# A change to a kernel

A Trainium2 kernel in raw Bass. Each change is traced through the code before it is run; then its result is given, and at the end why.

## The inputs

From the reference program:

~~~python
kernel_name = 'mk_vit_tower_d4_tok_img512_r4_fbfe20'
~~~

The reference program's inputs, by name, type and shape:

~~~text
x: float32 [64, 3, 96, 96]
L0_tok_w: float32 [128, 768]
L0_tok_b: float32 [128]
L0_attn_w_qkv: float32 [384, 128]
L0_attn_w_proj: float32 [128, 128]
L0_attn_b_proj: float32 [128]
L0_attn_ln_gamma: float32 [128]
L0_attn_ln_beta: float32 [128]
L0_ffn_rw: float32 [7, 128]
L0_ffn_rb: float32 [7]
L0_ffn_w1: float32 [8, 128, 512]
L0_ffn_b1: float32 [8, 512]
L0_ffn_w2: float32 [8, 512, 128]
L0_ffn_b2: float32 [8, 128]
L1_attn_W_in: float32 [128, 772]
L1_attn_conv_w: float32 [512, 4]
L1_attn_conv_b: float32 [512]
L1_attn_dt_bias: float32 [4]
L1_attn_A_log: float32 [4]
L1_attn_D_skip: float32 [4]
L1_attn_gnorm_w: float32 [256]
L1_attn_W_out: float32 [256, 128]
L1_attn_n1_g: float32 [128]
L1_attn_n1_b: float32 [128]
L1_attn_ffn_w1: float32 [128, 512]
L1_attn_ffn_b1: float32 [512]
L1_attn_ffn_w2: float32 [512, 128]
L1_attn_ffn_b2: float32 [128]
L1_attn_n3_g: float32 [128]
L1_attn_n3_b: float32 [128]
L1_ffn_Wr: float32 [128, 8]
L1_ffn_br: float32 [8]
L1_ffn_W1: float32 [8, 128, 512]
L1_ffn_b1: float32 [8, 512]
L1_ffn_W2: float32 [8, 512, 128]
L1_ffn_b2: float32 [8, 128]
L2_attn_WQ: float32 [8, 128, 64]
L2_attn_WV: float32 [8, 128, 64]
L2_attn_WU: float32 [512, 128]
L2_ffn_Wg: float32 [128, 8]
L2_ffn_W1: float32 [8, 128, 256]
L2_ffn_b1: float32 [8, 256]
L2_ffn_W2: float32 [8, 256, 128]
L2_ffn_b2: float32 [8, 128]
L3_attn_wq: float32 [8, 64, 16]
L3_attn_wk: float32 [8, 64, 16]
L3_attn_wv: float32 [8, 64, 16]
L3_attn_wo: float32 [128, 512]
L3_attn_gamma: float32 [128]
L3_attn_beta: float32 [128]
L3_ffn_r_w1: float32 [128, 32]
L3_ffn_r_b1: float32 [32]
L3_ffn_r_w2: float32 [32, 3]
L3_ffn_r_b2: float32 [3]
L3_ffn_wq0: float32 [128, 128]
L3_ffn_wk0: float32 [128, 128]
L3_ffn_wv0: float32 [128, 128]
L3_ffn_wo0: float32 [128, 128]
L3_ffn_wq1: float32 [128, 128]
L3_ffn_wk1: float32 [128, 64]
L3_ffn_wv1: float32 [128, 64]
L3_ffn_wo1: float32 [128, 128]
L3_ffn_wq2: float32 [128, 128]
L3_ffn_wk2: float32 [128, 16]
L3_ffn_wv2: float32 [128, 16]
L3_ffn_wo2: float32 [128, 128]
~~~

## The kernel

This version passes the check below. Parts that the changes do not touch are left out, as marked.

~~~python
from contextlib import ExitStack, contextmanager
import numpy as np
import concourse.bass as bass
from concourse import mybir
F32 = mybir.dt.float32
BF16 = mybir.dt.bfloat16
F32R = mybir.dt.float32r
ALU = mybir.AluOpType
ACT = mybir.ActivationFunctionType
AX = mybir.AxisListType.X
BATCH = 64
S = 36
D = 128
PATCH_K = 3 * 16 * 16
KC = PATCH_K // 128
TB = 3
P = TB * S
G = -(-BATCH // TB)
NH = 8
HD = 16
SLOT = 32
QUAD = 4
CHUNKS = [(c, min(QUAD, G - c)) for c in range(0, G, QUAD)]
NT = BATCH * S // 128
BLOCKS = [(t, min(4, NT - t)) for t in range(0, NT, 4)]
# ... lines 26 to 28 left out
    first = (depth + 2) // 2 * 2 + count % 2
# ... lines 30 to 38 left out
def at_least(eng, sem, value):
    if not isinstance(value, int) or value > 0:
        eng.wait_ge(sem, value)
# ... lines 42 to 44 left out
    for _ in range(n):
        pe.matmul(psum[:, 0:256], m.ident, m.const[:, 0:256], start=True, stop=True, skip_group_check=True)
class Weights:
    def __init__(self, wv, scale, wqk=None, wo=None, own=None, factors=None):
        self.wqk, self.wv, self.wo, self.scale, self.own, self.factors = wqk, wv, wo, scale, own, factors
        self.fold = factors is not None
# ... lines 51 to 54 left out
        def sem(name):
            made.append((again or ctx).enter_context(nc.semaphore(f"{prefix}_{name}")))
            return made[-1]
# ... lines 58 to 64 left out
def patch_phase(nc, m, io):
    with ExitStack() as ctx:
        sem = ctx.enter_context(semaphores(nc, "tok"))
        first_half = [sem(f"first_half{c}") for c in range(len(CHUNKS))]
        second_half = [sem(f"second_half{c}") for c in range(len(CHUNKS))]
        c_loaded, w_loaded, b_loaded = sem("c_loaded"), sem("w_loaded"), sem("b_loaded")
# ... lines 71 to 73 left out
        turned = sem("turned")
# ... lines 75 to 101 left out
            def turn(n):
                c, k = CHUNKS[n]
                pe.wait_ge(biased, n + 1)
                at_least(pe, h_ready, n - 1)
                for g in range(k):
                    mm = pe.transpose(m.bank[2 + n % 2][0:P, g * D:(g + 1) * D],
                                      hT[:, n % 2, g * P:(g + 1) * P], m.ident[:, :])
                mm.then_inc(turned, 1)
# ... lines 110 to 115 left out
        def _(act):
# ... lines 117 to 122 left out
            act.wait_ge(b_loaded, 16)
            for n, (c, k) in enumerate(CHUNKS):
                act.wait_ge(proj_psum, n + 1)
                at_least(act, turned, n - 1)
                act.activation(hT[:, n % 2, 0:k * P], m.bank[n % 2][:, 0:k * P], ACT.Identity,
                               bias=m.col("tok_b")).then_inc(biased, 1)
            act.wait_ge(rows_loaded, 32)
            act.activation(m.bconst[:, :], bload[:, :], ACT.Copy)
        @block.vector
        def _(dve):
            for n, (c, k) in enumerate(CHUNKS):
# ... lines 134 to 139 stand in the diff
    spare = row >= hd + TB
    used = hd + TB if spare else hd
    tiles = NH // heads_tile
# ... lines 143 to 147 left out
    with ExitStack() as ctx:
        sem = ctx.enter_context(semaphores(nc, name))
        sb = lambda s, shape, dt=F32: ctx.enter_context(nc.sbuf_tensor(f"{name}_{s}", shape, dt))
# ... lines 151 to 154 left out
        xn_ready = sem("xn_ready")
        xt_psum = sem("xt_psum")
# ... lines 157 to 160 left out
        v_ready = sem("v_ready")
        s_psum = sem("s_psum")
        max_ready = sem("max_ready")
        shift_ready = sem("shift_ready")
# ... lines 165 to 171 left out
        y_psum = sem("y_psum")
        y_done = sem("y_done")
# ... lines 174 to 213 left out
            h_done = sem("h_done")
# ... lines 215 to 219 left out
        xbank, obank, ptbank, sbank = m.bank[0], m.bank[2], m.bank[3], m.quad_bank
# ... lines 221 to 433 left out
        def _(dve):
# ... lines 435 to 457 left out
            def step(t, par):
# ... lines 459 to 511 left out
                if post_norm and live(t, 5):
                    g = t - 5
                    dve.wait_ge(y_done, g + 1)
                    dve.bn_stats(bnb[:, q, :], yt[:, q, :]).then_inc(post_stats, 1)
                    dve.drain()
                    dve.bn_aggr(mvb[:, q, :], bnb[:, q, :]).then_inc(post_stats, 1)
                if live(t, 4):
# ... lines 519 to 522 left out
                    dve.wait_ge(o_read, g + 1)
                    at_least(dve, y_psum, g)
# ... lines 525 to 534 stand in the diff
        sb = lambda s, shape, dt=F32: ctx.enter_context(nc.sbuf_tensor(f"{name}_{s}", shape, dt))
        w_loaded, wo_loaded, w_high, w_split = sem("w_loaded"), sem("wo_loaded"), sem("w_high"), sem("w_split")
        mask_psum, mask_ready = sem("mask_psum"), sem("mask_ready")
        x_stats, x_steps, x_rstd = sem("x_stats"), sem("x_steps"), sem("x_rstd")
        c_normed, c_psum, c_high, c_split = sem("c_normed"), sem("c_psum"), sem("c_high"), sem("c_split")
        xn_ready, xt_psum, xt_high, xt_split = sem("xn_ready"), sem("xt_psum"), sem("xt_high"), sem("xt_split")
        proj_psum, even_ready, odd_ready = sem("proj_psum"), sem("even_ready"), sem("odd_ready")
        s_psum, shift_ready, exps, rec_ready, normed = sem("s_psum"), sem("shift_ready"), sem("exps"), sem("rec_ready"), sem("normed")
        pt_psum, pt_ready, v_psum, v_ready = sem("pt_psum"), sem("pt_ready"), sem("v_psum"), sem("v_ready")
        o_psum, o_done, y_psum, y_done = sem("o_psum"), sem("o_done"), sem("y_psum"), sem("y_done")
# ... lines 545 to 548 left out
        x_bn, x_mv = sb("x_bn", [P, G, 6]), sb("x_mv", [P, G, 2])
        x_scale, x_shift = sb("x_scale", [P, G]), sb("x_shift", [P, G])
        xn = sb("xn", [P, 2, D])
        xp = sb("xp", [128, 2, 2, W], F32R)
# ... lines 553 to 558 left out
        xbank, pbank, obank, ptbank, sbank = m.bank[0], m.bank[1], m.bank[2], m.bank[3], m.quad_bank
        group = lambda t, k: t - k if 0 <= t - k < G else None
        place = lambda g: slice(g % 4 * P, (g % 4 + 1) * P)
# ... lines 562 to 572 stand in the diff
                pool.wait_ge(x_rstd, g // 4 + 1)
                at_least(pool, xt_psum, g - 9)
                pool.tensor_scalar(xn[:, g % 2, :], m.H[:, g * D:(g + 1) * D], x_scale[:, g:g + 1], x_shift[:, g:g + 1],
                                   ALU.mult, ALU.add).then_inc(xn_ready, 1)
            def scale_shift(n):
# ... lines 578 to 580 left out
                pool.wait_ge(x_stats, n + 1)
                pool.tensor_tensor(r, col(1), m.eps[0:P, :].broadcast_to([P, k]), ALU.add).then_inc(x_steps, 1)
                pool.wait_ge(x_steps, n * 3 + 1)
                pool.tensor_tensor(r, r, m.mhalf[0:P, :].broadcast_to([P, k]), ALU.pow).then_inc(x_steps, 1)
                pool.tensor_tensor(b, col(0), m.minus[0:P, :].broadcast_to([P, k]), ALU.mult).then_inc(x_steps, 1)
                pool.wait_ge(x_steps, n * 3 + 3)
                pool.tensor_tensor(b, b, r, ALU.mult).then_inc(x_rstd, 1)
            for n in range(3):
                scale_shift(n)
            normalise(8)
            scale_shift(3)
            for t in range(last):
                if t + 9 < G:
# ... lines 594 to 599 stand in the diff
                c, k = CHUNKS[s]
                pe.wait_ge(c_normed, s + 1)
                for g in range(k):
                    mm = pe.transpose((obank, ptbank)[s][:, g * P:(g + 1) * P], m.XN[:, (c + g) * D:(c + g + 1) * D], m.ident[0:P, 0:P])
                mm.then_inc(c_psum, 1)
            def project(s, n):
# ... lines 606 to 608 left out
                else:
                    pe.wait_ge(xt_split, 4 * (s - 2) + CHUNKS[s][1])
# ... lines 611 to 634 left out
            pe.matmul(xbank[0:P, 0:P], m.img[0:TB, :], m.not_img[0:TB, 0:P], start=True, stop=True).then_inc(mask_psum, 1)
# ... lines 636 to 638 left out
            pe.wait_ge(w_split, 1)
# ... lines 640 to 644 left out
            pe.wait_ge(wo_loaded, 16)
            pe.wait_ge(mask_ready, 1)
            for t in range(last):
                if (g := group(t, 0)) is not None:
                    scores(g, 0)
                if t + 8 < G:
# ... lines 651 to 656 stand in the diff
                    scores(g, 1)
                if (g := group(t, 2)) is not None:
                    pe.wait_ge(o_done, g + 1)
                    if t + 8 < G:
                        pe.wait_ge(xt_split, t + 1)
# ... lines 662 to 670 stand in the diff
                    project(t // 4 + 1, 2 * (t % 4))
                if (g := group(t, 0)) is not None:
                    if t >= 2:
                        pe.wait_ge(y_done, t - 1)
                    else:
                        pe.wait_ge(xt_split, t + 1)
# ... lines 677 to 681 left out
                if (g := group(t, 1)) is not None:
                    at_least(pe, o_done, g)
                    pe.wait_ge(pt_ready, 2 * g + 2)
                    pe.wait_ge(v_ready, g + 1)
                    for tile in range(tiles):
                        for b in range(2):
                            n = 4 * (tile // 2) + 2 * b + tile % 2
# ... lines 689 to 694 stand in the diff
                c, k = CHUNKS[s]
                act.wait_ge(x_rstd, s + 1)
                for g in range(c, c + k):
                    ins = act.activation(m.XN[:, g * D:(g + 1) * D], m.H[:, g * D:(g + 1) * D], ACT.Identity,
                                         scale=x_scale[:, g:g + 1], bias=x_shift[:, g:g + 1])
                ins.then_inc(c_normed, 1)
            def chunk_high(s):
                act.wait_ge(c_psum, s + 1)
                act.activation(xp[:, 0, s, :], (obank, ptbank)[s][:, 0:W], ACT.Copy).then_inc(c_high, 1)
# ... lines 704 to 723 left out
            act.activation(wp[:, 0, :], wqk[:, 0, :], ACT.Copy).then_inc(w_high, 1)
# ... lines 725 to 732 left out
            for t in range(last):
                if t + 8 < G:
                    g = t + 8
# ... lines 736 to 741 stand in the diff
                    exponentials(g, 0)
                if (g := group(t, 1)) is not None:
                    turned(g, 1)
                if t // 4 + 1 < nb:
                    even(t // 4 + 1, 2 * (t % 4))
                if (g := group(t, 0)) is not None:
                    act.wait_ge(v_psum, g + 1)
# ... lines 749 to 754 stand in the diff
                c, k = CHUNKS[s]
                for g in range(c, c + k):
                    dve.bn_stats(x_bn[:, g, :], m.H[:, g * D:(g + 1) * D])
                dve.drain()
                for g in range(c, c + k):
                    ins = dve.bn_aggr(x_mv[:, g, :], x_bn[:, g, :])
                ins.then_inc(x_stats, 1)
            def chunk_low(s):
                dve.wait_ge(c_high, s + 1)
                dve.tensor_tensor(xp[:, 1, s, :], (obank, ptbank)[s][:, 0:W], xp[:, 0, s, :], ALU.subtract).then_inc(c_split, 1)
# ... lines 765 to 778 left out
            def divide(g, half):
                here = slice(4 * half, 4 * half + 4)
                dve.wait_ge(exps, 2 * g + half + 1)
                dve.reciprocal(rec[:, g % 2, here], total[:, g % 2, here]).then_inc(rec_ready, 1)
                dve.wait_ge(rec_ready, 2 * g + half + 1)
                dve.tensor_tensor(E[:, g % 2, here, :], E[:, g % 2, here, :], rec[:, g % 2, here].unsqueeze(2).broadcast_to([P, 4, P]),
                                  ALU.mult).then_inc(normed, 1)
# ... lines 786 to 789 left out
            dve.wait_ge(w_high, 1)
            dve.tensor_tensor(wp[:, 1, :], wqk[:, 0, :], wp[:, 0, :], ALU.subtract).then_inc(w_split, 1)
# ... lines 792 to 798 left out
            odd(0, 7)
            dve.wait_ge(mask_ready, 1)
# ... lines 801 to 829 stand in the diff
            dve.bn_stats(bn6[:, g, :], src[:, g * D:(g + 1) * D])
        dve.drain()
        for g in range(c, c + k):
            ins = dve.bn_aggr(mv[:, g, :], bn6[:, g, :])
        ins.then_inc(done, 1)
def inverse_deviations(pool, m, mv, rstd, stats_ready, var_eps, rstd_ready):
    for n, (c, k) in enumerate(CHUNKS):
        pool.wait_ge(stats_ready, n + 1)
        r = rstd[:, c:c + k]
        pool.tensor_tensor(r, mv[:, c:c + k, 1:2].rearrange("p g c -> p (g c)"), m.eps[0:P, :].broadcast_to([P, k]), ALU.add).then_inc(var_eps, 1)
        pool.wait_ge(var_eps, n + 1)
        pool.tensor_tensor(r, r, m.mhalf[0:P, :].broadcast_to([P, k]), ALU.pow).then_inc(rstd_ready, 1)
def prepare_phase(nc, m, name, router=None, bias=None, means=False, tiled=False, rows=None, raw_rows=None):
    width, count = (128, NT) if tiled else (P, G)
    with ExitStack() as ctx:
        sem = ctx.enter_context(semaphores(nc, name, m.kept))
        sb = lambda s, shape, dt=F32: ctx.enter_context(nc.sbuf_tensor(f"{name}_{s}", shape, dt))
# ... lines 847 to 850 left out
        xn_ready = sem("xn_ready")
        xt_psum = sem("xt_psum")
        xt_ready = sem("xt_ready")
        lg_psum = sem("lg_psum")
# ... lines 855 to 859 left out
        wr = sb("wr", [128, 8]) if router is not None else None
# ... lines 861 to 890 left out
            def route(n):
                c, k = CHUNKS[n]
                pe.wait_ge(xt_ready, n + 1)
                for t in range(c * P // width, min((c + k) * P // width, count)):
                    mm = pe.matmul(m.bank[2][0:width, t * 8:(t + 1) * 8], m.XT[:, t * width:(t + 1) * width], wr[:, :], start=True, stop=True)
                return mm
# ... lines 897 to 947 left out
def first_best(dve, m, then, dst, src, tmp, top, shape):
# ... lines 949 to 953 left out
    then(dve.tensor_tensor(dst, tmp, top.unsqueeze(2).broadcast_to(shape), ALU.is_equal))
def tree_gates(m, sem, sb):
    own, sig = sem("gate_chain"), sem("gate_sigmoid")
# ... lines 957 to 963 stand in the diff
        dve.wait_ge(sig, 1)
        then(dve.tensor_scalar(left[:, :, :], right[:, :, :], -1.0, 1.0, ALU.mult, ALU.add))
        gate = m.GATE[:, :].rearrange("p (g e) -> p g e", e=8)
        for i in range(2):
            up = (left, right)[i][:, :, 0:1]
# ... lines 969 to 973 left out
def best_gates(m, sem, sb, best):
    own, own2, exped, shifted = sem("gate_start"), sem("gate_chain"), sem("gate_exped"), sem("gate_shifted")
    top, tot = sb("top", [128, NT]), sb("tot", [128, NT])
    pr, one, two, tmp = (sb(s, [128, NT, 8]) for s in ("pr", "one", "two", "tmp"))
    shape = [128, NT, 8]
    gate = m.GATE[:, :].rearrange("p (g e) -> p g e", e=8)
    wide = lambda x: x[:, :].unsqueeze(2).broadcast_to(shape)
    def first(dve):
# ... lines 982 to 988 stand in the diff
        then = chained(dve, own2)
# ... lines 990 to 1000 left out
        else:
            then(dve.scalar_tensor_tensor(out=two[:, :, :], in0=one[:, :, :], scalar=-2.0, in1=pr[:, :, :], op0=ALU.mult, op1=ALU.add))
            first_best(dve, m, then, two[:, :, :], two[:, :, :], tmp[:, :, :], top[:, :], shape)
# ... lines 1004 to 1010 stand in the diff
    before = 0 if b2 is None else 1
    every = before + experts * nb
    with ExitStack() as ctx:
        sem = ctx.enter_context(semaphores(nc, name))
        sb = lambda s, shape, dt=F32: ctx.enter_context(nc.sbuf_tensor(f"{name}_{s}", shape, dt))
        w1_loaded = [sem("w1_loaded0"), sem("w1_loaded1")]
        loaded = [sem("loaded0"), sem("loaded1")]
        b_loaded = sem("b_loaded")
        hid_psum = sem("hid_psum")
        hid_ready = sem("hid_ready")
        w_high = sem("w_high")
        w_split = sem("w_split")
        x_split = sem("x_split")
        y_psum = sem("y_psum")
        y_used = sem("y_used")
        w1s = sb("w1s", [128, 2, chunks * 128])
        w2s = sb("w2s", [128, 2, chunks * 128])
        b1s = sb("b1s", [128, 2, chunks])
        w1p = sb("w1p", [128, 2, 2, chunks * 128], F32R)
        xp = sb("xp", [128, 2, count * W], F32R)
        hid = sb("hid", [128, 2, chunks, QUAD * W])
        if b2 is not None:
            b2s = sb("b2s", [128, QUAD, D])
            gs = sb("gs", [128, nb * QUAD, SLOT])
            gT = sb("gT", [128, nb * 128])
            dst = sb("y", [128, NT * D])
            yt_psum = sem("yt_psum")
            yt_ready = sem("yt_ready")
            back_psum = sem("back_psum")
            h_done = sem("h_done")
            gs_ready = sem("gs_ready")
            gt_psum = sem("gt_psum")
            gt_ready = sem("gt_ready")
# ... lines 1044 to 1047 left out
            def load(e, u):
                sp.dma_start(w1s[:, u, :], w1[bass.ds(e, 1), :, :].rearrange("e p n -> (e p) n")).then_inc(w1_loaded[u], 16)
                sp.dma_start(b1s[:, u, :], b1[bass.ds(e, 1), :, :].rearrange("e p n -> (e p) n")).then_inc(loaded[u], 16)
                sp.dma_start(w2s[:, u, :], w2[bass.ds(e, 1), :, :].rearrange("e p n -> (e p) n")).then_inc(loaded[u], 16)
# ... lines 1052 to 1079 left out
                def up(n):
                    c0, k = blocks[n]
                    for c in range(chunks):
                        i = n * chunks + c
                        if i >= 4:
                            pe.wait_ge(hid_ready, e * (nb * chunks) + (i - 3))
                        for a, b in PARTS:
                            mm = pe.matmul(m.quad_bank[:, i % 4, 0:k * W], w1p[:, u, a, c * 128:(c + 1) * 128],
                                           xp[:, b, c0 * W:(c0 + k) * W], start=((a, b) == PARTS[0]), stop=((a, b) == PARTS[-1]))
                        mm.then_inc(hid_psum, 1)
                def down(n):
                    c0, k = blocks[n]
                    pe.wait_ge(hid_ready, e * (nb * chunks) + (n + 1) * chunks)
                    if n == 0:
                        at_least(pe, y_used, e * nb + before)
                    elif n > 1:
                        pe.wait_ge(y_used, e * nb + (n - 1 + before))
                    for g in range(k):
                        for c in range(chunks):
                            mm = pe.matmul(m.bank[n % 2][0:W, g * D:(g + 1) * D], hid[:, n % 2, c, g * W:(g + 1) * W],
                                           w2s[:, u, c * 128:(c + 1) * 128], start=(c == 0), stop=(c == chunks - 1))
                    mm.then_inc(y_psum, 1)
# ... lines 1102 to 1142 left out
            def expert(e, j, u):
                act.wait_ge(loaded[u], (j + 1) * 32)
                for n, (c0, k) in enumerate(blocks):
                    for c in range(chunks):
                        act.wait_ge(hid_psum, e * (nb * chunks) + (n * chunks + c + 1))
                        if n > 1 and c == 0:
                            act.wait_ge(y_psum, e * nb + (n - 1))
                        act.activation(hid[:, n % 2, c, 0:k * W], m.quad_bank[:, (n * chunks + c) % 4, 0:k * W], func,
                                       bias=b1s[:, u, c:c + 1]).then_inc(hid_ready, 1)
# ... lines 1152 to 1214 left out
ES = 8
ROUTE = {}
for _name, _width in (("before", P), ("ones", 8 * G), ("full", NT), ("tile", 43), ("slot", 128), ("high", 2 * G), ("low", 2 * G), ("real", 1)):
# ... lines 1218 to 1222 left out
    tiles = (best * BATCH * S + ES * 127) // 128
# ... lines 1224 to 1227 left out
        sem = ctx.enter_context(semaphores(nc, name))
        sb = lambda s, shape, dt=F32: ctx.enter_context(nc.sbuf_tensor(f"{name}_{s}", shape, dt))
# ... lines 1230 to 1236 left out
        xt_psum, xt_ready = sem("xt_psum"), sem("xt_ready")
        staged, hid_psum, hid_ready = sem("staged"), sem("hid_psum"), sem("hid_ready")
        y_psum, y_done = sem("y_psum"), sem("y_done")
        loaded = [sem(f"loaded{n}") for n in range(len(CHUNKS))]
        h_done = sem("h_done")
# ... lines 1242 to 1250 left out
        one = [sb(f"one{k}", [P, ES, G]) for k in range(best)]
        both = sb("both", [P, ES, G]) if best == 2 else one[0]
# ... lines 1253 to 1261 left out
        expert = sb("expert", [1, tiles, ES])
# ... lines 1263 to 1266 left out
        dst = sb("dst", [128, tiles], mybir.dt.uint32)
# ... lines 1268 to 1271 left out
        hid = sb("hid", [128, 2, hid_n])
# ... lines 1273 to 1276 left out
        shape = [P, G, ES]
# ... lines 1278 to 1330 left out
            def turn(j):
                pe.wait_ge(gathered[j % XB], 16 * (j // XB + 1))
                at_least(pe, xt_ready, j - 1)
                pe.transpose(m.bank[2 + j % 2][:, 0:128], xs[:, j % XB, :], m.ident[:, :]).then_inc(xt_psum, 1)
            def up(j):
                pe.wait_ge(xt_ready, j + 1)
                pe.wait_ge(staged, j + 1)
                for h in range(halves):
                    at_least(pe, hid_ready, j * halves + h - 3)
                    for c in range(2):
                        n = (2 * h + c) * 128
                        mm = pe.matmul(m.quad_bank[:, (j * halves + h) % 4, c * 128:(c + 1) * 128], w1t[:, j % 3, n:n + 128],
                                       xT[:, j % 2, :], start=True, stop=True)
                    mm.then_inc(hid_psum, 1)
            def down(j):
                pe.wait_ge(hid_ready, (j + 1) * halves)
                at_least(pe, y_done, j - 1)
                for c in range(chunks):
                    mm = pe.matmul(m.bank[j % 2][:, 0:D], hid[:, j % 2, c * 128:(c + 1) * 128], w2t[:, j % 3, c * 128:(c + 1) * 128],
                                   start=(c == 0), stop=(c == chunks - 1))
                mm.then_inc(y_psum, 1)
# ... lines 1352 to 1400 left out
            then(dve.tensor_tensor_scan(run[:, :], const("ones"), totals, 0.0, ALU.mult, ALU.add))
# ... lines 1402 to 1408 left out
            then(dve.tensor_tensor_scan(until[:, :], const("ones")[:, 0:ES], need[:, :], 0.0, ALU.mult, ALU.add))
# ... lines 1410 to 1427 left out
            then(dve.tensor_tensor(of_id[:, :, 0, :], of_tile[:, :, :], tok("high"), ALU.mult))
            then(dve.tensor_tensor(of_id[:, :, 1, :], of_tile[:, :, :], tok("low"), ALU.mult))
# ... lines 1430 to 1493 left out
PADDED = S + TAPS - 1
def state_phase(nc, m, io):
    nb = len(CHUNKS)
    last = G + 6
    with ExitStack() as ctx:
        sem = ctx.enter_context(semaphores(nc, "ss"))
        sb = lambda s, shape, dt=F32: ctx.enter_context(nc.sbuf_tensor(f"ss_{s}", shape, dt))
        r_loaded, t_loaded, w_loaded = sem("r_loaded"), sem("t_loaded"), sem("w_loaded")
        x_stats, x_steps, x_rstd = sem("x_stats"), sem("x_steps"), sem("x_rstd")
        xn_ready, xt_psum, xt_ready = sem("xn_ready"), sem("xt_psum"), sem("xt_ready")
        lg_psum, lg_ready, absolute, exped, dt_chain = sem("lg_psum"), sem("lg_ready"), sem("absolute"), sem("exped"), sem("dt_chain")
# ... lines 1505 to 1510 left out
        masked, xdt_ready, mix_ready, y_psum = sem("masked"), sem("xdt_ready"), sem("mix_ready"), sem("y_psum")
        xd_ready, ys_ready, yz_ready = sem("xd_ready"), sem("ys_ready"), sem("yz_ready")
        ssq_ready, rms_steps, rms_ready = sem("ssq_ready"), sem("rms_steps"), sem("rms_ready")
        yt_psum, yt_ready, o_psum, sum_ready = sem("yt_psum"), sem("yt_ready"), sem("o_psum"), sem("sum_ready")
        stats, eps_added, rstd_ready = sem("stats"), sem("eps_added"), sem("rstd_ready")
        normed, scaled = sem("normed"), sem("scaled")
        t_psum, t_ready, t_split = sem("t_psum"), sem("t_ready"), sem("t_split")
        x_bn, x_mv = sb("x_bn", [P, G, 6]), sb("x_mv", [P, G, 2])
        x_scale, x_shift = sb("x_scale", [P, G]), sb("x_shift", [P, G])
        wr = sb("wr", [128, 8])
# ... lines 1521 to 1529 left out
        xp = sb("xp", [128, 2, 2, QUAD * TB, PADDED], F32R)
# ... lines 1531 to 1546 left out
        seg_bank, y_bank, o_bank, t_bank = (m.quad_bank[:, b, :] for b in range(4))
        conv_bank = lambda s, c: [m.bank[2], m.bank[3], y_bank, o_bank][c] if s == 0 else m.bank[2]
        group = lambda t, k: t - k if 0 <= t - k < G else None
# ... lines 1550 to 1566 left out
            def high(s):
                x, hi, _, k = xp_views(s)
                pool.wait_ge(xt_ready, s + 1)
                pool.tensor_tensor(hi, x, m.one.unsqueeze(2).broadcast_to([128, k * TB, S]), ALU.mult).then_inc(xp_high, 1)
            def low(s):
                x, hi, lo, _ = xp_views(s)
                pool.wait_ge(xp_high, s + 1)
                pool.tensor_tensor(lo, x, hi, ALU.subtract).then_inc(xp_ready, 1)
# ... lines 1575 to 1619 left out
            def route(n):
                c, k = CHUNKS[n]
                pe.wait_ge(xt_ready, n + 1)
                for g in range(c, c + k):
                    mm = pe.matmul(t_bank[0:P, g * 8:(g + 1) * 8], m.XT[:, g * P:(g + 1) * P], wr[:, :], start=True, stop=True)
                return mm
# ... lines 1626 to 1853 left out
    nb = len(CHUNKS)
    hid_n = 4 * 128
    with ExitStack() as ctx:
        sem = ctx.enter_context(semaphores(nc, "fs", m.kept))
        sb = lambda s, shape, dt=F32: ctx.enter_context(nc.sbuf_tensor(f"fs_{s}", shape, dt))
        w1_loaded, loaded = sem("w1_loaded"), sem("loaded")
        w_high, w_split = sem("w_high"), sem("w_split")
        moved = sem("moved")
        hid_psum, hid_ready, y_psum, t_sum = sem("hid_psum"), sem("hid_ready"), sem("y_psum"), sem("t_sum")
# ... lines 1863 to 1916 left out
            def up(n):
                c0, k = CHUNKS[n]
                for c in range(4):
                    i = n * 4 + c
                    if i >= 4:
                        pe.wait_ge(hid_ready, i - 3)
                    for a, b in PARTS:
                        mm = pe.matmul(m.quad_bank[:, i % 4, 0:k * P], w1p[:, a, c * 128:(c + 1) * 128],
                                       m.XP[:, b, c0 * P:(c0 + k) * P], start=((a, b) == PARTS[0]), stop=((a, b) == PARTS[-1]))
                    mm.then_inc(hid_psum, 1)
            def down(n):
                c0, k = CHUNKS[n]
                pe.wait_ge(hid_ready, (n + 1) * 4)
                if n > 1:
                    pe.wait_ge(t_sum, n - 1)
                for g in range(k):
                    for c in range(4):
                        mm = pe.matmul(m.bank[n % 2][0:P, g * D:(g + 1) * D], hid[:, n % 2, c, g * P:(g + 1) * P],
                                       w2s[:, c * 128:(c + 1) * 128], start=(c == 0), stop=(c == 3))
                mm.then_inc(y_psum, 1)
            def turn(n):
                c, k = CHUNKS[n]
                pe.wait_ge(xn_ready, n + 1)
                at_least(pe, xt_ready, n)
                for g in range(k):
                    mm = pe.transpose(m.bank[3][:, g * P:(g + 1) * P], m.XN[:, (c + g) * D:(c + g + 1) * D], m.ident[0:P, 0:P])
                mm.then_inc(xt_psum, 1)
            def route(n):
                c, k = CHUNKS[n]
                pe.wait_ge(xt_ready, n + 1)
                for g in range(c, c + k):
                    mm = pe.matmul(m.bank[2][0:P, g * 8:(g + 1) * 8], m.XT[:, g * P:(g + 1) * P], wr[:, :], start=True, stop=True)
                mm.then_inc(lg_psum, 1)
# ... lines 1950 to 2082 left out
SETS = 3
# ... lines 2084 to 2089 left out
def routes_phase(nc, m):
    B = G * TB
# ... lines 2092 to 2223 left out
            def load(j, dst, src, loaded, used_up, cols):
                if 0 <= j < NG:
                    e = sp.value_load(m.SET_OF[0:1, j:j + 1], min_val=0, max_val=SETS - 1)
                    if j > 1:
                        sp.wait_ge(used_up, j - 1)
                    sp.dma_start(dst[:, j % 2, :], src[bass.ds(e, 1)].rearrange("e p n -> p (e n)")).then_inc(loaded[j % 2], 16)
# ... lines 2230 to 2436 left out
def build(nc, io, out):
    with ExitStack() as ctx:
# ... lines 2439 to 2444 left out
        m.cols = ctx.enter_context(nc.sbuf_tensor("cols", list(io["cols"].shape), F32))
        m.rows = ctx.enter_context(nc.sbuf_tensor("rows", list(io["rows"].shape), F32))
# ... lines 2447 to 2481 left out
        prepare_phase(nc, m, "p0", io["f0_router"], m.small("rb0", p=128), tiled=True)
        experts_phase(nc, m, "f0", io["f0_w1"], io["f0_w2"], io["f0_b1"], ACT.Gelu, 8, 4, io["f0_b2"], gates=tree_gates)
        state_phase(nc, m, io)
# ... lines 2485 to 2493 stand in the diff
        batch_norm_phase(nc, m)
        rows = nc.dram_tensor("a3_rows", (G * P, 2 * D), F32).ap()
        stored = prepare_phase(nc, m, "p4", means=True, rows=rows[:, 0:D], raw_rows=rows[:, D:2 * D])
# ... lines 2497 to 2648 left out
~~~

## The check

Each version is built for the chip and then run in the instruction-level simulator with its race detector on. The run must end, and the outputs must be finite and agree with the reference within bounds. A version can fail by a data race, a semaphore race, a deadlock, NaN or inf, wrong values, a read of memory that it has not written, or a refusal by the build. The simulator fills memory that was never written with NaN and refuses most reads of bytes that still belong to an earlier tile.

## Change 1, to the kernel above

~~~diff
--- before.py
+++ after.py
@@ -134,6 +134,223 @@
                 dve.wait_ge(turned, n + 1)
                 dve.tensor_copy(m.H[:, c * D:(c + k) * D], m.bank[2 + n % 2][0:P, 0:k * D]).then_inc(h_ready, 1)
             dve.wait_ge(h_ready, len(CHUNKS))
+PARTS = [(0, 0), (0, 1), (1, 0)]
+class Mixture:
+    def __init__(self, nc, m, ctx, sem, name, io, bias, func, experts, chunks, gates):
+        sb = lambda s, shape, dt=F32: ctx.enter_context(nc.sbuf_tensor(f"{name}_{s}", shape, dt))
+        self.m, self.bias, self.func, self.experts, self.chunks = m, bias, func, experts, chunks
+        self.w1, self.w2, self.b1, self.b2, self.router = (io[f"{name}_{s}"] for s in ("w1", "w2", "b1", "b2", "router"))
+        self.nb = len(BLOCKS)
+        self.every = 1 + experts * self.nb
+        self.w1_loaded, self.loaded = [sem("w1_loaded0"), sem("w1_loaded1")], [sem("loaded0"), sem("loaded1")]
+        self.r_loaded, self.b_loaded = sem("r_loaded"), sem("b_loaded")
+        self.r_high, self.r_split, self.w_high, self.w_split = sem("r_high"), sem("r_split"), sem("w_high"), sem("w_split")
+        self.x_stats, self.x_steps, self.xn_ready = sem("x_stats"), sem("x_steps"), sem("xn_ready")
+        self.xt_psum, self.x_high, self.x_split = sem("xt_psum"), sem("x_high"), sem("x_split")
+        self.lg_psum, self.lg_ready, self.cleared = sem("lg_psum"), sem("lg_ready"), sem("cleared")
+        self.hid_psum, self.hid_ready, self.y_psum, self.y_used = sem("hid_psum"), sem("hid_ready"), sem("y_psum"), sem("y_used")
+        self.gs_ready, self.gt_psum, self.gt_ready = sem("gs_ready"), sem("gt_psum"), sem("gt_ready")
+        self.yt_psum, self.yt_ready, self.back_psum, self.h_done = sem("yt_psum"), sem("yt_ready"), sem("back_psum"), sem("h_done")
+        self.w1s, self.w2s = sb("w1s", [128, 2, chunks * 128]), sb("w2s", [128, 2, chunks * 128])
+        self.b1s = sb("b1s", [128, 2, chunks])
+        self.w1p = sb("w1p", [128, 2, 2, chunks * 128], F32R)
+        self.xp = m.XP
+        self.x_bn, self.x_mv, self.x_rstd = sb("x_bn", [P, G, 6]), sb("x_mv", [P, G, 2]), sb("x_rstd", [P, G])
+        self.wr, self.wrp = sb("wr", [128, 8]), sb("wrp", [128, 2, 8], F32R)
+        self.hid = sb("hid", [128, 2, chunks, 512])
+        self.b2s = sb("b2s", [128, QUAD, D])
+        self.gs, self.gT = sb("gs", [128, self.nb * QUAD, SLOT]), sb("gT", [128, self.nb * 128])
+        self.dst = m.XT[:, 0:NT * D]
+        self.gates_first, self.gates_middle, self.gates_last = gates(m, sem, sb)
+        self.y_bank = lambda n: m.bank[2 + n % 2]
+        self.groups_in = lambda tiles: min(G, -(-tiles * 128 // P))
+    def sync(self, sp):
+        def load(e, u):
+            sp.dma_start(self.w1s[:, u, :], self.w1[bass.ds(e, 1), :, :].rearrange("e p n -> (e p) n")).then_inc(self.w1_loaded[u], 16)
+            sp.dma_start(self.b1s[:, u, :], self.b1[bass.ds(e, 1), :, :].rearrange("e p n -> (e p) n")).then_inc(self.loaded[u], 16)
+            sp.dma_start(self.w2s[:, u, :], self.w2[bass.ds(e, 1), :, :].rearrange("e p n -> (e p) n")).then_inc(self.loaded[u], 16)
+        sp.dma_start(self.wr[:, :], self.router).then_inc(self.r_loaded, 16)
+        load(0, 0)
+        load(1, 1)
+        sp.dma_start(self.b2s[:, :, :], self.b2).then_inc(self.b_loaded, 16)
+        with sp.Fori(1, self.experts // 2) as j:
+            for u in range(2):
+                sp.wait_ge(self.y_psum, (j * 2 + (u - 1)) * self.nb)
+                load(j * 2 + u, u)
+    def clear(self, pool):
+        pool.memset(self.dst, 0.0).then_inc(self.y_used, 1)
+        pool.memset(self.gs[:, :, :].rearrange("p g e -> p (g e)"), 0.0).then_inc(self.cleared, 1)
+    def split_router(self, pool):
+        pool.wait_ge(self.r_loaded, 16)
+        pool.tensor_tensor(self.wrp[:, 0, :], self.wr[:, :], self.m.one.broadcast_to([128, 8]), ALU.mult).then_inc(self.r_high, 1)
+        pool.wait_ge(self.r_high, 1)
+        pool.tensor_tensor(self.wrp[:, 1, :], self.wr[:, :], self.wrp[:, 0, :], ALU.subtract).then_inc(self.r_split, 1)
+    def split_weights(self, pool, e, j, u):
+        pool.wait_ge(self.w1_loaded[u], (j + 1) * 16)
+        if not isinstance(e, int):
+            pool.wait_ge(self.y_psum, (j * 2 + (u - 1)) * self.nb)
+        ones = self.m.one.broadcast_to([128, self.chunks * 128])
+        pool.tensor_tensor(self.w1p[:, u, 0, :], self.w1s[:, u, :], ones, ALU.mult).then_inc(self.w_high, 1)
+        pool.wait_ge(self.w_high, e + 1)
+        pool.tensor_tensor(self.w1p[:, u, 1, :], self.w1s[:, u, :], self.w1p[:, u, 0, :], ALU.subtract).then_inc(self.w_split, 1)
+    def stats(self, dve, g):
+        dve.bn_stats(self.x_bn[:, g, :], self.m.H[:, g * D:(g + 1) * D])
+        dve.drain()
+        dve.bn_aggr(self.x_mv[:, g, :], self.x_bn[:, g, :]).then_inc(self.x_stats, 1)
+    def normalise(self, pool, g):
+        r = self.x_rstd[:, g:g + 1]
+        pool.wait_ge(self.x_stats, g + 1)
+        pool.tensor_tensor(r, self.x_mv[:, g, 1:2], self.m.eps[0:P, :], ALU.add).then_inc(self.x_steps, 1)
+        pool.wait_ge(self.x_steps, 2 * g + 1)
+        pool.tensor_tensor(r, r, self.m.mhalf[0:P, :], ALU.pow).then_inc(self.x_steps, 1)
+        pool.wait_ge(self.x_steps, 2 * g + 2)
+        pool.tensor_scalar(self.m.XN[:, g * D:(g + 1) * D], self.m.H[:, g * D:(g + 1) * D], self.x_mv[:, g, 0:1], r,
+                           ALU.subtract, ALU.mult).then_inc(self.xn_ready, 1)
+    def turn(self, pe, g, psum):
+        pe.wait_ge(self.xn_ready, g + 1)
+        pe.transpose(psum, self.m.XN[:, g * D:(g + 1) * D], self.m.ident[0:P, 0:P]).then_inc(self.xt_psum, 1)
+    def high(self, act, g, psum):
+        act.wait_ge(self.xt_psum, g + 1)
+        act.activation(self.xp[:, 0, g * P:(g + 1) * P], psum, ACT.Copy).then_inc(self.x_high, 1)
+    def low(self, dve, g, psum):
+        dve.wait_ge(self.x_high, g + 1)
+        dve.tensor_tensor(self.xp[:, 1, g * P:(g + 1) * P], psum, self.xp[:, 0, g * P:(g + 1) * P], ALU.subtract).then_inc(self.x_split, 1)
+    def route(self, pe, first, end, psum):
+        pe.wait_ge(self.r_split, 1)
+        pe.wait_ge(self.x_split, self.groups_in(end))
+        for t in range(first, end):
+            for a, b in PARTS:
+                mm = pe.matmul(psum[:, t * 8:(t + 1) * 8], self.xp[:, b, t * 128:(t + 1) * 128], self.wrp[:, a, :],
+                               start=((a, b) == PARTS[0]), stop=((a, b) == PARTS[-1]))
+        mm.then_inc(self.lg_psum, 1)
+    def up(self, pe, e, u, n):
+        c0, k = BLOCKS[n]
+        if n == 0:
+            pe.wait_ge(self.w_split, e + 1)
+        if isinstance(e, int) and e == 0:
+            pe.wait_ge(self.x_split, self.groups_in(c0 + k))
+        for c in range(self.chunks):
+            i = n * self.chunks + c
+            if i >= 4:
+                pe.wait_ge(self.hid_ready, e * (self.nb * self.chunks) + (i - 3))
+            for a, b in PARTS:
+                mm = pe.matmul(self.m.quad_bank[:, i % 4, 0:k * 128], self.w1p[:, u, a, c * 128:(c + 1) * 128],
+                               self.xp[:, b, c0 * 128:(c0 + k) * 128], start=((a, b) == PARTS[0]), stop=((a, b) == PARTS[-1]))
+            mm.then_inc(self.hid_psum, 1)
+    def down(self, pe, e, j, u, n):
+        k = BLOCKS[n][1]
+        if n == 0:
+            pe.wait_ge(self.loaded[u], (j + 1) * 32)
+        pe.wait_ge(self.hid_ready, e * (self.nb * self.chunks) + (n + 1) * self.chunks)
+        if n == 0:
+            at_least(pe, self.y_used, e * self.nb + 1)
+        elif n > 1:
+            pe.wait_ge(self.y_used, e * self.nb + n)
+        for g in range(k):
+            for c in range(self.chunks):
+                mm = pe.matmul(self.y_bank(n)[:, g * D:(g + 1) * D], self.hid[:, n % 2, c, g * 128:(g + 1) * 128],
+                               self.w2s[:, u, c * 128:(c + 1) * 128], start=(c == 0), stop=(c == self.chunks - 1))
+        mm.then_inc(self.y_psum, 1)
+    def gelus(self, act, e, j, u, n):
+        k = BLOCKS[n][1]
+        if n == 0:
+            act.wait_ge(self.loaded[u], (j + 1) * 32)
+        for c in range(self.chunks):
+            i = n * self.chunks + c
+            act.wait_ge(self.hid_psum, e * (self.nb * self.chunks) + (i + 1))
+            if n > 1 and c == 0:
+                act.wait_ge(self.y_psum, e * self.nb + (n - 1))
+            act.activation(self.hid[:, n % 2, c, 0:k * 128], self.m.quad_bank[:, i % 4, 0:k * 128], self.func,
+                           bias=self.b1s[:, u, c:c + 1]).then_inc(self.hid_ready, 1)
+    def logits(self, dve, psum, batches):
+        dve.wait_ge(self.lg_psum, batches)
+        dve.tensor_tensor(self.m.LG[:, 0:NT * 8].rearrange("p (g e) -> p g e", e=8), psum[:, 0:NT * 8].rearrange("p (g e) -> p g e", e=8),
+                          self.bias.unsqueeze(1).broadcast_to([128, NT, 8]), ALU.add).then_inc(self.lg_ready, 1)
+        dve.wait_ge(self.lg_ready, 1)
+        self.gates_first(dve)
+        self.gates_last(dve)
+        dve.drain()
+        dve.wait_ge(self.cleared, 1)
+        dve.tensor_copy(self.gs[:, 0:NT, 0:8], self.m.GATE[:, :].rearrange("p (g e) -> p g e", e=8)).then_inc(self.gs_ready, 1)
+    def gpsimd(self, pool):
+        with pool.Fori(1, self.experts // 2) as j:
+            for u in range(2):
+                self.split_weights(pool, j * 2 + u, j, u)
+    def tensor(self, pe):
+        m, nb = self.m, self.nb
+        def expert(e, j, u):
+            self.up(pe, e, u, 0)
+            for n in range(1, nb):
+                self.up(pe, e, u, n)
+                self.down(pe, e, j, u, n - 1)
+            self.down(pe, e, j, u, nb - 1)
+        expert(1, 0, 1)
+        with pe.Fori(1, self.experts // 2) as j:
+            for u in range(2):
+                expert(j * 2 + u, j, u)
+        pe.wait_ge(self.gs_ready, 1)
+        for n in range(nb):
+            mm = pe.transpose(m.quad_bank[:, n // 4, n % 4 * 128:(n % 4 + 1) * 128],
+                              self.gs[:, n * QUAD:(n + 1) * QUAD, :].rearrange("p g e -> p (g e)"), m.ident[:, :])
+        mm.then_inc(self.gt_psum, 1)
+        pe.wait_ge(self.b_loaded, 16)
+        pe.wait_ge(self.gt_ready, 2)
+        pe.wait_ge(self.y_used, self.every)
+        for n, (t0, k) in enumerate(BLOCKS):
+            at_least(pe, self.yt_ready, n - 1)
+            for t in range(k):
+                out = m.bank[n % 2][:, t * 128:(t + 1) * 128]
+                pe.matmul(out, self.dst[:, (t0 + t) * D:(t0 + t + 1) * D], m.ident[:, :], start=True, stop=False)
+                mm = pe.matmul(out, self.b2s[:, t, :], self.gT[:, n * 128:(n + 1) * 128], start=False, stop=True)
+            mm.then_inc(self.yt_psum, 1)
+        for n, (c, k) in enumerate(CHUNKS):
+            pe.wait_ge(self.yt_ready, min(nb, -(-(c + k) * P // 512)))
+            at_least(pe, self.h_done, n - 1)
+            for g in range(k):
+                tokens = min(P, NT * 128 - (c + g) * P)
+                mm = pe.transpose(m.bank[2 + n % 2][0:tokens, g * D:(g + 1) * D], m.YT[:, (c + g) * P:(c + g) * P + tokens], m.ident[:, :])
+            mm.then_inc(self.back_psum, 1)
+    def scalar(self, act):
+        m, nb = self.m, self.nb
+        def expert(e, j, u):
+            for n in range(nb):
+                self.gelus(act, e, j, u, n)
+        expert(1, 0, 1)
+        with act.Fori(1, self.experts // 2) as j:
+            for u in range(2):
+                expert(j * 2 + u, j, u)
+        act.wait_ge(self.gt_psum, 1)
+        for b in range(2):
+            k = min(4, nb - 4 * b)
+            act.activation(self.gT[:, 4 * b * 128:(4 * b + k) * 128], m.quad_bank[:, b, 0:k * 128], ACT.Copy).then_inc(self.gt_ready, 1)
+        for n, (t0, k) in enumerate(BLOCKS):
+            act.wait_ge(self.yt_psum, n + 1)
+            act.activation(m.YT[:, t0 * 128:(t0 + k) * 128], m.bank[n % 2][:, 0:k * 128], ACT.Copy).then_inc(self.yt_ready, 1)
+    def vector(self, dve):
+        m = self.m
+        with dve.Fori(0, self.experts) as e:
+            at_least(dve, self.y_used, e * self.nb + 1)
+            for n, (c0, k) in enumerate(BLOCKS):
+                dve.wait_ge(self.y_psum, e * self.nb + (n + 1))
+                y = self.y_bank(n)[:, 0:k * D]
+                for g in range(c0, c0 + k):
+                    h = self.dst[:, g * D:(g + 1) * D]
+                    ins = dve.scalar_tensor_tensor(out=h, in0=y[:, (g - c0) * D:(g - c0 + 1) * D],
+                                                   scalar=m.GATE[:, bass.ds(e + g * 8, 1)], in1=h,
+                                                   op0=ALU.mult, op1=ALU.add)
+                ins.then_inc(self.y_used, 1)
+        dve.wait_ge(self.y_used, self.every)
+        for n, (c, k) in enumerate(CHUNKS):
+            dve.wait_ge(self.back_psum, n + 1)
+            full = k if (c + k) * P <= NT * 128 else k - 1
+            h = m.H[:, c * D:(c + full) * D]
+            ins = dve.tensor_tensor(h, h, m.bank[2 + n % 2][0:P, 0:full * D], ALU.add)
+            if full < k:
+                last = NT * 128 - (c + full) * P
+                h = m.H[0:last, (c + full) * D:(c + k) * D]
+                ins = dve.tensor_tensor(h, h, m.bank[2 + n % 2][0:last, full * D:k * D], ALU.add)
+            ins.then_inc(self.h_done, 1)
+        dve.wait_ge(self.h_done, len(CHUNKS))
 def attention_phase(nc, m, name, w, hd=HD, ending="add", early=None):
     row = SLOT if hd == HD else hd
     heads_tile = 128 // row
@@ -525,10 +742,12 @@
                     dve.tensor_tensor(oT[:, :], o_at, recT[:, :], ALU.mult).then_inc(o_done, 1)
             steps(dve, step, depth)
             dve.wait_ge(y_done, G)
-def wide_attention_phase(nc, m, name, io):
+def wide_attention_phase(nc, m, name, io, follow):
     hd, tiles, nb = 64, 4, len(CHUNKS)
     scale = hd ** -0.5
-    last = G + 2
+    last = G + 3
+    turned_in = lambda t: [t - 4] if 4 <= t < G else [G - 4, G - 3] if t == G else [t - 3] if t > G else []
+    turned_by = lambda t: min(G, max(0, t - 3)) if t < G else t - 2
     W = QUAD * P
     with ExitStack() as ctx:
         sem = ctx.enter_context(semaphores(nc, name))
@@ -562,11 +781,14 @@
         cols = lambda s: CHUNKS[s][1] * P
         proj_bank = lambda s, n: sbank[:, n % 4, :] if s == 0 else pbank
         parts = [(half, b, j) for half in range(2) for b in range(2) for j in range(2)]
+        mix = follow(nc, m, ctx, lambda n: sem("f_" + n))
+        turn_at = lambda i: xbank[:, (1 + i) * P:(2 + i) * P]
         block = ctx.enter_context(nc.Block())
         @block.sync
         def _(sp):
             sp.dma_start(wqk[:, :, :], io["a1_wqk"]).then_inc(w_loaded, 16)
             sp.dma_start(wo[:, :, :], io["a1_wo"]).then_inc(wo_loaded, 16)
+            mix.sync(sp)
         @block.gpsimd
         def _(pool):
             def normalise(g):
@@ -594,6 +816,15 @@
                     normalise(t + 9)
                 if t in (2, 3):
                     scale_shift(t + 2)
+                if t == 4:
+                    mix.split_router(pool)
+                if t == 6:
+                    mix.clear(pool)
+                if t in (10, 12):
+                    mix.split_weights(pool, (t - 10) // 2, 0, (t - 10) // 2)
+                if (g := group(t, 2)) is not None:
+                    mix.normalise(pool, g)
+            mix.gpsimd(pool)
         @block.tensor
         def _(pe):
             def turn_chunk(s):
@@ -651,6 +882,13 @@
                     pe.wait_ge(xn_ready, t + 1)
                     at_least(pe, v_ready, t)
                     pe.transpose(xbank[:, 0:P], xn[:, t % 2, :], m.ident[0:P, 0:P]).then_inc(xt_psum, 1)
+                pe.wait_ge(even_ready, 4)
+                for i, g in enumerate(turned_in(t)):
+                    if t <= G:
+                        pe.wait_ge(v_ready, t)
+                    else:
+                        pe.wait_ge(y_done, t - 2)
+                    mix.turn(pe, g, turn_at(i))
                 if (g := group(t, 1)) is not None:
                     probabilities(g, 0)
                 if (g := group(t, 0)) is not None:
@@ -662,9 +900,13 @@
                     else:
                         pe.wait_ge(v_ready, min(t, G))
                         at_least(pe, y_done, g)
+                    at_least(pe, mix.x_split, turned_by(t))
                     for tile in range(tiles):
                         mm = pe.matmul(xbank[0:P, 0:D], oT[:, tile * P:(tile + 1) * P], wo[:, tile, :], start=(tile == 0), stop=(tile == tiles - 1))
                     mm.then_inc(y_psum, 1)
+                if t == G:
+                    pe.wait_ge(shift_ready, 2 * G)
+                    mix.up(pe, 0, 0, 0)
                 if (g := group(t, 1)) is not None:
                     probabilities(g, 1)
                 if t // 4 + 1 < nb:
@@ -689,6 +931,20 @@
                             mm = pe.matmul(obank[hd * b:hd * (b + 1), tile * P:(tile + 1) * P], v[:, g % 2, 2 * tile + b, :], pT[:, g % 2, n, :],
                                            start=True, stop=True)
                     mm.then_inc(o_psum, 1)
+                if t == G - 2:
+                    mix.route(pe, 0, 8, pbank)
+                if t == G - 1:
+                    mix.route(pe, 8, 15, pbank)
+                if t == G:
+                    mix.route(pe, 15, 16, pbank)
+                    mix.up(pe, 0, 0, 1)
+            mix.route(pe, 16, NT, pbank)
+            mix.down(pe, 0, 0, 0, 0)
+            for n in range(2, mix.nb):
+                mix.up(pe, 0, 0, n)
+                mix.down(pe, 0, 0, 0, n - 1)
+            mix.down(pe, 0, 0, 0, mix.nb - 1)
+            mix.tensor(pe)
         @block.scalar
         def _(act):
             def chunk_norm(s):
@@ -736,6 +992,8 @@
                     act.wait_ge(xt_psum, t + 1)
                     at_least(act, proj_psum, 8 * (g // 4 - 1))
                     act.activation(xp[:, 0, g // 4 % 2, place(g)], xbank[:, 0:P], ACT.Copy).then_inc(xt_high, 1)
+                for i, g in enumerate(turned_in(t)):
+                    mix.high(act, g, turn_at(i))
                 if (g := group(t, 1)) is not None:
                     turned(g, 0)
                 if (g := group(t, 0)) is not None:
@@ -749,6 +1007,12 @@
                     at_least(act, o_psum, g - 1)
                     act.activation(v[:, g % 2, :, :].rearrange("p n c -> p (n c)"), xbank[0:P, 0:NH * hd], ACT.Copy).then_inc(v_ready, 1)
                     exponentials(g, 1)
+                if t in (G, G + 1):
+                    mix.gelus(act, 0, 0, 0, t - G)
+            mix.gates_middle(act, mix.lg_ready)
+            for n in range(2, mix.nb):
+                mix.gelus(act, 0, 0, 0, n)
+            mix.scalar(act)
         @block.vector
         def _(dve):
             def statistics(s):
@@ -801,29 +1065,35 @@
             for t in range(last):
                 if (g := group(t, 0)) is not None:
                     mask_scores(g, 0)
+                if t + 8 < G:
+                    g = t + 8
+                    dve.wait_ge(xt_high, t + 1)
+                    dve.tensor_tensor(xp[:, 1, g // 4 % 2, place(g)], xbank[:, 0:P], xp[:, 0, g // 4 % 2, place(g)], ALU.subtract).then_inc(xt_split, 1)
+                for i, g in enumerate(turned_in(t)):
+                    mix.low(dve, g, turn_at(i))
                 if (g := group(t, 1)) is not None:
                     divide(g, 1)
                 if (g := group(t, 0)) is not None:
                     mask_scores(g, 1)
-                if t + 8 < G:
-                    g = t + 8
-                    dve.wait_ge(xt_high, t + 1)
-                    dve.tensor_tensor(xp[:, 1, g // 4 % 2, place(g)], xbank[:, 0:P], xp[:, 0, g // 4 % 2, place(g)], ALU.subtract).then_inc(xt_split, 1)
                 if t in (1, 2):
                     statistics(t + 3)
                 if (g := group(t, 2)) is not None:
                     dve.wait_ge(y_psum, g + 1)
                     h = m.H[:, g * D:(g + 1) * D]
                     dve.tensor_tensor(h, h, xbank[0:P, 0:D], ALU.add).then_inc(y_done, 1)
+                if (g := group(t, 0)) is not None:
+                    divide(g, 0)
+                if (g := group(t, 2)) is not None:
+                    dve.wait_ge(y_done, g + 1)
+                    mix.stats(dve, g)
                 if t // 4 + 1 < nb:
                     odd(t // 4 + 1, 2 * (t % 4) + 1)
-                if (g := group(t, 0)) is not None:
-                    divide(g, 0)
                 if (g := group(t, 1)) is not None:
                     dve.wait_ge(o_psum, g + 1)
                     at_least(dve, y_psum, g)
                     dve.tensor_copy(oT[:, :], obank[:, 0:tiles * P]).then_inc(o_done, 1)
-            dve.wait_ge(y_done, G)
+            mix.logits(dve, pbank, 4)
+            mix.vector(dve)
 def group_statistics(dve, src, bn6, mv, done):
     for c, k in CHUNKS:
         for g in range(c, c + k):
@@ -957,7 +1227,9 @@
     left, right, lv1 = sb("left", [128, NT, 8]), sb("right", [128, NT, 8]), sb("lv1", [128, NT, 4])
     def first(dve):
         pass
-    def middle(act):
+    def middle(act, ready=None):
+        if ready is not None:
+            act.wait_ge(ready, 1)
         act.activation(right[:, :, :].rearrange("p g e -> p (g e)"), m.LG[:, 0:NT * 8], ACT.Sigmoid).then_inc(sig, 1)
     def last(dve):
         then = chained(dve, own)
@@ -982,7 +1254,7 @@
         then = chained(dve, own)
         then(dve.tensor_reduce(top[:, :], m.TLG, AX, ALU.max))
         dve.tensor_tensor(pr[:, :, :], m.TLG, wide(top), ALU.subtract).then_inc(shifted, 1)
-    def middle(act):
+    def middle(act, ready=None):
         act.wait_ge(shifted, 1)
         act.activation(pr[:, :, :].rearrange("p g e -> p (g e)"), pr[:, :, :].rearrange("p g e -> p (g e)"), ACT.Exp).then_inc(exped, 1)
     def last(dve):
@@ -1004,7 +1276,6 @@
             then(dve.tensor_tensor(one[:, :, :], one[:, :, :], two[:, :, :], ALU.add))
             then(dve.tensor_tensor(gate, pr[:, :, :], one[:, :, :], ALU.mult))
     return first, middle, last
-PARTS = [(0, 0), (0, 1), (1, 0)]
 def experts_phase(nc, m, name, w1, w2, b1, func, experts, chunks, b2=None, dst=None, gates=None):
     W, count, blocks = (P, G, CHUNKS) if b2 is None else (128, NT, BLOCKS)
     nb = len(blocks)
@@ -2485,9 +2756,9 @@
         x_rows, y_rows = (nc.dram_tensor(f"f1_{n}", (G * P, D), F32).ap() for n in ("x_rows", "y_rows"))
         stored = ffn_phase(nc, m, io, x_rows)
         sorted_experts_phase(nc, m, "f1", io, ACT.Gelu, 4, 1, stored, x_rows, y_rows)
-        wide_attention_phase(nc, m, "a1", io)
-        prepare_phase(nc, m, "p3", io["f2_router"], m.small("none", p=128), tiled=True)
-        experts_phase(nc, m, "f2", io["f2_w1"], io["f2_w2"], io["f2_b1"], ACT.Gelu_apprx_tanh, 8, 2, io["f2_b2"], gates=lambda *a: best_gates(*a, 2))
+        f2 = lambda nc, m, ctx, sem: Mixture(nc, m, ctx, sem, "f2", io, m.small("none", p=128), ACT.Gelu_apprx_tanh, 8, 2,
+                                             lambda *a: best_gates(*a, 2))
+        wide_attention_phase(nc, m, "a1", io, f2)
         w = Weights(None, 64 ** -0.5, own=io["a2_own"], factors=io["a2_factors"])
         attention_phase(nc, m, "a2", w, ending="channels",
                         early=lambda sp: sp.dma_start(m.rw[:, :], io["rt_w"]).then_inc(m.rw_loaded, 16))
~~~

### Trace

1. Hunks in order.
- `PARTS` moves up, and the new class `Mixture` holds the f2 expert layer: its semaphores, w1s/w2s/w1p/hid/gs/gT, and `m.XP`, `m.XT` (as `dst`), `m.XN`, `m.YT`, banks 0-3 and `quad_bank`.
- `wide_attention_phase` takes `follow`; `last` goes from G+2 to G+3; `turned_in` and `turned_by` are added.
- sync gains `mix.sync`. Pool gains `split_router`, `clear`, `split_weights` and `normalise`.
- PE gains an `even_ready` wait, turns into xbank columns 108:324, an `x_split` wait before y, routes into pbank, `up` at t=G, and a tail.
- ACT gains `high`, `gelus` and `gates_middle`. DVE gets a moved xt_split subtract and a moved `divide(g, 0)`, plus `low`, `stats`, `logits` and `vector`.
- `middle` gains `ready`. In the build, p3 and f2 are replaced by the `f2` lambda.

2. Constants: P=108, G=22, NT=18. CHUNKS has 6 entries; BLOCKS has 5, with k=4,4,4,4,2. `last`=25, so t runs 0..24.

3. Does every group get turned once? t=4 gives [0], t=21 gives [17], t=22 gives [18,19], t=23 gives [20], t=24 gives [21]. `turned_by` gives 1 at t=4, 18 at 21, 20 at 22 and 21 at 23. These match the cumulative counts.

4. Are turned inputs ready? Group t-2 gets y, stats and `mix.normalise` in step t. PE turns t-4 in step t, which needs pool step t-2. At t=22 `xn_ready`≥20 needs group 19 from step 21; at t=24, group 21 from step 23. Pool `normalise(t+9)` now sits behind DVE stats of step t-1, while PE consumes that group a step later. No cycle appears.

5. Do xbank bytes clash? `turn_at(0)` is 108:216, y is 0:128 and v is 0:512. Before a turn with t≤22, PE waits `v_ready`≥t; v of step t-1 was itself behind `y_done`≥t-2, so the y read of group t-3 is finished. At t=23 and 24 the wait is `y_done`≥21 and ≥22. Before y, `at_least(pe, mix.x_split, turned_by(t))` covers both the ACT and DVE reads of the turn. v then waits `y_done`≥t-1. Byte overlaps are closed.

6. Does the bank itself clash? For t=4..13 PE transposes xn into xbank 0:108, increments `xt_psum`, then turns into 108:216 while ACT may be reading 0:108. DVE may subtract from 0:108 while ACT runs `mix.high` on 108:216. At t=22 the second turn likewise runs beside the read of the first. The columns are disjoint, but the bank and quadrants are the same. The Trainium skill's PSUM page says such pairs raise PSUM_COLLISION on the chip even with disjoint columns. The printed lines do not order these pairs. Whether this check works by bank or by bytes is not visible; the finding stays open.

7. XN: `chunk_norm` writes groups 0..7 and PE reads them before its loop. Pool overwrites group 0 only after `x_stats`≥1, which follows `y_psum`≥1, which PE issues after those transposes. Matmuls complete in program order, so the read is over.

8. The DVE subtract moved ahead of `divide(g, 1)`. It needs `xt_high` t+1, the first ACT action of step t, fed by PE's transpose after `scores(g, 0)`. None of these wait on a later DVE action of step t. `divide(t, 0)` needs exps 2t+1. ACT reaches that after `turned(t-1, 0)`, fed by `normed` from DVE step t-1. This order makes progress. The `even_ready`≥4 wait concerns chunk 0's four even tiles; their issue lines are omitted, though `odd(0,7)` precedes the DVE loop.

9. Routes: tiles to 8 need 10 groups (t=20 has 17), to 15 need 18 (t=21 has 18), to 16 need 19 (t=22 has 20), and to 18 need 22 after the loop. Four increments match `logits(dve, pbank, 4)`. pbank's last projection is at t=19. Scores of group 20 consume those tiles before the route, though their wait lines are omitted. Each three-part accumulation closes before the next starts.

10. `up(0)` at t=22 writes quad banks 0,1 after `shift_ready`≥44. Could ACT's exponentials of group 21 half 1 still read a score bank? `mask_scores` and `exponentials` are omitted, so this rests on unseen lines. `up(1)`, on banks 2,3, follows `probabilities(21,1)`. Input groups needed are 5 and 10, both ready, and `w_split`≥1 comes from pool step 10.

11. Tail: `down(0)` uses bank 2, last read as obank before `o_done`≥22; `y_used`≥1 comes from `clear`. `down(2)` needs `y_used`≥2, so DVE must pass the gates. ACT runs `gates_middle` before `gelus` n=2, and `up(2)` needs only earlier hid_ready and `x_split`≥15, which `route` has already waited for, so there is no deadlock. `down(n>1)` waits for `y_used`≥5e+n, that is, block n-2 consumed.

12. Slots between experts: hid[0] of expert e is overwritten only after its `hid_psum`, which PE issues after the previous expert's `down(4)`. Quad banks at i<4 are covered by `down(4)` having waited for all `hid_ready`. w1p[u] and w1s[u] reuse waits `y_psum`≥(e-1)*5, the end of expert e-2. Each loaded[u] sees its two DMAs and a wait for the full 32 before the next pair is issued.

13. Gates: `lg_ready` orders the LG write before first; `dve.drain()` precedes the read of GATE into gs; `cleared` orders the memset. gs has 20 groups, all zeroed, so the transposes of n=4 read written bytes. gT is filled with 512+128 columns and `gt_ready`=2.

14. Output: `y_used`≥41 = 1+8*5. YT uses banks 0,1, whose earlier readers are done. `yt_ready` bounds are 1,2,3,4,5,5. Group 21 has 2304-2268=36 tokens, and DVE adds exactly 36 rows. `h_done` ends at 6.

15. Legality and space: Pool touches only SBUF. Growth is about 27 KB per partition; the wide phase's other tensors are omitted, so no total can be formed. 67 semaphores in the phase are below the 256 on the core, of which some are reserved. `m.XP` reaches 2376 columns, the extent the ffn phase already reads. The allocation of XT and YT is omitted.

16. Weighing: counts, shapes and byte-level orders close. The riskiest new access is the turn into xbank 108:216. Its overlap with y at 108:128 is closed by the `mix.x_split` wait. The remaining threat is same-bank concurrency in step 6, followed by the unseen readers of quad banks 0,1. A pass is more likely than not, with a race as the alternative.

Verdict before the run: it passes the check (chance of passing: 64 in 100).

### Result

The version failed with a data race.

~~~text
PsumBankConflict: PSUM bank conflict (core 0): Activation READ(bank0) and the earlier PE WRITE(bank0) both use PSUM bank 0, partitions 0-31, and nothing orders them: the earlier instruction is PE instruction #3343 and engine Activation is only synchronized with PE instructions through #3342.
Prior Instruction I-9762 :  PE Matmult wait:S[a1_f_xn_ready]>=1 out=[dt.float32@bank0_set+108:[[512, 128], [1, 108]]] in=[dt.float32@const_set:[[349, 108], [1, 108]], dt.float32@XN_set:[[2816, 108], [1, 128]]] start_tensor_calc=True stop_tensor_calc=True is_transpose=True tile_size=(128, 128) tile_position=(0, 0)  update:S[a1_f_xt_psum]++1
Current Instruction I-11624 : ACT Activation wait:S[a1_proj_psum]>=16 out=[dt.float32r@a1_xp_set+432:[[1728, 128], [1, 108]]] in=[dt.float32@bank0_set:[[512, 128], [1, 108]], 0, 1, 0] func=ActivationFunctionType.Copy  update:S[a1_xt_high]++1
~~~

## Trying a fix

Step 6 found this. PE instruction #3343 is group 0's turn into `bank0` columns 108:216; the Activation read is the `xt_high` copy of 0:108 at t=4. Before each turn, PE needs `xt_split` at t+1 and, for t=22's second turn, `mix.x_split` at g.

~~~diff
--- before.py
+++ after.py
@@ -889,4 +889,7 @@
                     else:
                         pe.wait_ge(y_done, t - 2)
+                    if t + 8 < G:
+                        pe.wait_ge(xt_split, t + 1)
+                    at_least(pe, mix.x_split, g)
                     mix.turn(pe, g, turn_at(i))
                 if (g := group(t, 1)) is not None:
~~~

`xt_split` follows `xt_high`, so both reads of 0:108 end before the turn, and `mix.high` follows the subtract. At t=22 the second turn waits for both reads of the first. The DVE subtract comes before `low`, and its inputs precede the turn, so no cycle shows, provided that `mask_scores(g, 0)` needs nothing from `probabilities(t-1, 0)`. The unseen readers of quad banks 0 and 1 in step 10 remain the main risk. Chance of passing: 70 in 100.

The patched version passed the check.

The run bears out the bank-order cause, and the patch cures it with real waits. "Before each turn" is too wide: the `xt_split` wait applies to t=4..13. The `mix.x_split` wait adds order at t=22's second turn alone. PE gives up running turns beside those reads. The forecast's proviso on left-out `mask_scores` was a guess. Neither wait was tested alone, and the patched version was not run on a chip.

## Why change 1 failed

Two engines' accesses to one PSUM bank and partition quadrant need an order between them, even in disjoint columns; the Trainium skill's PSUM page gives this rule. Before the change `xbank` held one tile at a time: `xt_high`, `xt_split`, `y_done` and `v_ready` handed it on.

A chip would be harmed when the two overlap: that page measured TensorE write against ScalarE read raising PSUM_COLLISION, with wrong data for colliding readers. This kernel on a chip: not run.

The trace in hindsight. Step 6 found the reported pair, the DVE against ACT pair and the t=22 pair, and said that "The printed lines do not order these pairs." It then left the finding open because "Whether this check works by bank or by bytes is not visible". The PSUM rule goes by bank and quadrant, and the check has a race detector, so unordered pairs that break the rule were reason to forecast a data race.

Step 16 went wrong by weighing this gap as a mere threat and forecasting a pass. Its statement that the `mix.x_split` wait closes the overlap with y is true, but in the failing version that wait orders the later y write and not ACT's read beside the turn. Step 5 closed bytes only, which was too narrow a test for PSUM.

The patched version has none of step 6's three pairs. The `xt_split` wait puts the turn, and so `mix.high`, behind both reads of columns 0:108. At t=22 the second turn waits for `mix.x_split`≥19, which follows both reads of group 18. Steps 2 and 3 recount correctly.

To carry over. When a change puts a second tile into free columns of a PSUM bank already in use, check that every access by another engine is ordered by bank and quadrant. Either the second write waits for the readers of the first tile, or the readers' semaphore covers the last PE write issued to that bank before the read. Readers on two engines need an order between them as well.
